# A change to a kernel

A Trainium2 kernel in raw Bass for eight cores. Each change is traced through the code before it is run; then its result is given, and at the end why.

## The inputs

From the reference program:

~~~python
kernel_name = 'mk_adaln_d1_jaxref_r8_4d2b70'
~~~

The reference program's inputs, by name, type and shape, before any split over the cores:

~~~text
L0_attn_x: float32 [8, 512, 128]
L0_attn_Wqkv: float32 [384, 128]
L0_attn_Wg: float32 [16, 128]
L0_attn_bg: float32 [16]
L0_attn_Wb: float32 [16, 128]
L0_attn_bb: float32 [16]
L0_attn_Wout: float32 [128, 128]
L0_ffn_norm1_w: float32 [128]
L0_ffn_norm2_w: float32 [128]
L0_ffn_wq: float32 [128, 128]
L0_ffn_wk: float32 [128, 128]
L0_ffn_wv: float32 [128, 128]
L0_ffn_wo: float32 [128, 128]
L0_ffn_router_w: float32 [128, 8]
L0_ffn_sh_gate: float32 [128, 256]
L0_ffn_sh_up: float32 [128, 256]
L0_ffn_sh_down: float32 [256, 128]
L0_ffn_e_gate: float32 [8, 128, 256]
L0_ffn_e_up: float32 [8, 128, 256]
L0_ffn_e_down: float32 [8, 256, 128]
L0_c: float32 [8, 128]
L0_wmod: float32 [128, 768]
~~~

## The kernel

This version passes the check below. Parts that the changes do not touch are left out, as marked.

~~~python
from contextlib import ExitStack
import concourse.bass as bass
from concourse import mybir
F32 = mybir.dt.float32
BF16 = mybir.dt.bfloat16
F32R = mybir.dt.float32r
ALU = mybir.AluOpType
ACT = mybir.ActivationFunctionType
AX = mybir.AxisListType.X
AXY = mybir.AxisListType.XY
P = 128
def adaln_block(nc, x, c, wmod, w_in, w_out, biases, w_attn, w_rout, norms, w_experts, out):
    T, D = x.shape
    H = (w_in.shape[1] - 3 * D) // 2
    DH = D // H
# ... lines 16 to 18 left out
    NF = FF // P
    NE = E + 1
    LN_EPS, RMS_EPS, L2_EPS = 1e-5, 1e-6, 1e-12
    SCALE = float(DH) ** -0.5
    assert D == P and NT * P == T
    NSEG = P // H
    L = T // NSEG
    C = DH
    N = L // C
    R = 2 * DH
    HALF = N // 2
    WARM_START = 14
# ... lines 31 to 40 stand in the diff
    KPART = (0, 1, 2, 0, 1, 0)
    ROWS = DH * len(QPART)
    MROWS = 3
    NP = H // 2
    HT, TPH = T // 2, NT // 2
    NU = 2 * TPH
    PLACED = 3
    GP = 3
    GC = DH + 1
    NM = NE * NF
    LAG = 8
    NGU = 4
# ... lines 53 to 57 left out
    with top:
        def sem(name):
            return top.enter_context(nc.semaphore(name))
        def sb(name, shape, dt=F32, stack=top):
            return stack.enter_context(nc.sbuf_tensor(name, shape, dt))
        psum = top.enter_context(nc.psum_tensor("psum", [P, 8, 512], F32))
        def bank(i):
            return psum[:, i, :]
        x_tok = sb("x_tok", [P, NT, D])
        rows = sb("rows", [P, 4, D])
        ident = sb("ident", [P, P])
# ... lines 69 to 102 left out
        s_gates = sem("modulation_guarded")
        s_cols = sem("modulation_columns")
        s_stats = sem("ln_statistics")
        s_var = sem("ln_variances")
        s_rstd = sem("roots")
        s_xn = sem("x_normalised")
        s_xnT = sem("x_transposed")
        s_hT = sem("h_modulated")
        s_proj = sem("projected")
        s_qkv_act = sem("projection_out_act")
        s_qkv_dve = sem("projection_out_dve")
        s_lanes = sem("lanes_transposed")
# ... lines 115 to 126 stand in the diff
        s_qss = sem("q_squares_summed")
        s_kk = sem("key_products")
        s_kks = sem("key_products_summed")
        s_lm = sem("late_columns_scaled")
# ... lines 131 to 136 stand in the diff
        s_rhs = sem("pool_right_hand_sides")
        s_wz = sem("chunk_rows_solved")
        s_tb = sem("transfer_products")
        s_vz = sem("value_right_hand_sides")
        s_tbs = sem("transfers_summed")
        s_tbo = sem("transfers_out")
        s_qg = sem("q_decayed")
        s_pp = sem("output_factor_products")
        s_pps = sem("output_factors_summed")
        s_py = sem("output_factors_out")
        s_state = sem("states")
        s_op = sem("output_products")
# ... lines 149 to 163 left out
        s_vch = sem("vector_chain")
# ... lines 165 to 167 left out
        with ExitStack() as gdn:
            def gb(name, shape, dt=F32):
                return sb(name, shape, dt, gdn)
            c_col = gb("c_col", [P, 1])
            c_silu = gb("c_silu", [P, 1])
            c_wide = gb("c_wide", [P, P])
            wmod_sb = gb("wmod_sb", [P, 6 * D])
            bias_sb = gb("bias_sb", [P, 2])
            scale_shift = gb("scale_shift", [P, 2])
            gb_sign = gb("gb_sign", [P, 1])
            xn = gb("xn", [P, NT, D])
            hT = gb("hT", [P, T])
            PPS = sum(N * (C - j) * R for j in range(C))
            early = gb("projections_then_products", [P, PPS])
            qkv = early[0:L, 0:3 * NSEG * D].rearrange("p (s g d) -> p s g d", s=3, g=NSEG)
            gates = early[0:L, 3 * NSEG * D:3 * NSEG * D + 2 * NSEG * H].rearrange("p (s g h) -> p s g h", s=2, g=NSEG)
            pp, at = [], 0
            for j in range(C):
                size = N * (C - j) * R
                pp.append(early[:, at:at + size].rearrange("p (n i r) -> p n i r", n=N, r=R))
                at += size
            sq = gb("sq", [P, 2, DH, L])
# ... lines 190 to 201 stand in the diff
            kd = gb("kd", [P, N, C, DH])
            qg = gb("qg", [P, N, C, DH])
            gdiag = gb("gdiag", [P, N, DH, R])
            amp = gb("amp", [P, DH, N, C, C])
            oprod = amp[:, :, :, :, :].rearrange("p d n i j -> p (d n i j)")[:, 0:NO * C * R * DH].rearrange("p (b k i r) -> p b k i r", b=NO, i=C, r=R)
            tb = gb("tb", [P, 2, C, HALF, DH, R])
            TB = C * HALF * R * DH
            tb0 = tb[:, 0].rearrange("p i n k r -> p (i n k r)")
            o16 = tb0[:, 0:L * R].rearrange("p (t r) -> p t r", r=R)
            tok16 = tb0[0:L, L * R:L * R + 2 * NSEG * D].rearrange("p (i s h d) -> p i s h d", i=2, s=NSEG, h=H)
            rT = tb0[:, L * R + 2 * NSEG * D:L * R + 2 * NSEG * D + T]
            tb1 = tb[:, 1].rearrange("p i n k r -> p (i n k r)")
            SS, SD = (NSEG - 1) * DH * DH, (NSEG - 1) * D
            bpick = tb1[:, 0:SS].rearrange("p (s j k) -> p s j k", j=DH, k=DH)
            mseg = tb1[:, SS:2 * SS].rearrange("p (s j k) -> p s j k", j=DH, k=DH)
            sx = tb1[:, 2 * SS:2 * SS + SD].rearrange("p (s h k) -> p s h k", h=H, k=DH)
            sbd = tb1[:, 2 * SS + SD:2 * SS + 2 * SD].rearrange("p (s c) -> p s c", c=D)
            assert L * R + 2 * NSEG * D + T <= TB and 2 * SS + 2 * SD <= TB
            py = gb("py", [P, N, C, R])
# ... lines 221 to 232 stand in the diff
            rep = gb("rep", [P, NSEG, H, DH])
            head_mask = gb("head_mask", [P, H])
            row_mask = gb("row_mask", [P, DH])
            cprod = gb("cprod", [P, NSEG - 1, DH, DH + 1])
            start = gb("start", [P, NSEG, DH])
        ffn = top.enter_context(ExitStack())
        def fb(name, shape, dt=F32):
            return sb(name, shape, dt, ffn)
        qs = fb("qs", [P, NP, T], BF16)
        ks = fb("ks", [P, NP, T], BF16)
        w_hi = fb("w_hi", [P, NE, 2 * FF], F32R)
        w_lo = fb("w_lo", [P, NE, 2 * FF], F32R)
# ... lines 245 to 260 left out
        after = ex[:, :, :, :].rearrange("p b k t -> p (b k t)")
# ... lines 262 to 446 left out
        def _(sp):
# ... lines 448 to 454 left out
            sp.dma_start(norm_w[:, :], norms).then_inc(s_wf, 16)
# ... lines 456 to 458 left out
            def store(i, first, n, part, broadcast, ready, value):
                sp.wait_ge(ready, value)
                src = parts[PLACED * 2 * DH:P, i, part:part + 1, :] if broadcast else parts[PLACED * 2 * DH:P, i, part:part + n, :]
                if broadcast and n > 1:
                    src = src.broadcast_to([P - PLACED * 2 * DH, n, T])
# ... lines 464 to 498 left out
        def _(pool):
            done = [0]
            def link(ins):
                done[0] += 1
                ins.then_inc(s_pch, 1)
                pool.wait_ge(s_pch, done[0])
            link(pool.memset(ident[:, :], 0.0))
            link(pool.affine_select(out=ident[:, :], in_=ident[:, :], compare_op=ALU.not_equal, fill=1.0, base=0,
                                    pattern=[[-1, P]], channel_multiplier=1))
            pool.sem_inc(s_ident, 1)
# ... lines 509 to 517 left out
                link(pool.tensor_tensor(above[:, 0:n], src, eps_wide[:, small, 0:n], ALU.add))
                pool.tensor_tensor(dst, above[:, 0:n], minus_half[:, 0:n], ALU.pow).then_inc(s_to, 1)
            root(s_var, NT, mv[:, :, 1], 0, rstd[:, :], s_rstd)
            link(pool.memset(head_mask[:, :], 1.0))
            link(pool.affine_select(out=head_mask[:, :], in_=head_mask[:, :], compare_op=ALU.is_ge, fill=0.0, base=0,
                                    pattern=[[-DH, H]], channel_multiplier=1))
            link(pool.affine_select(out=head_mask[:, :], in_=head_mask[:, :], compare_op=ALU.is_ge, fill=0.0, base=DH - 1,
                                    pattern=[[DH, H]], channel_multiplier=-1))
            link(pool.memset(gdiag[:, :, :, :], 0.0))
            link(pool.memset(sprod[:, 1:N, DH:R, :, DH:DH + 1], 0.0))
            link(pool.tensor_copy(rep[:, :, :, :], ident[:, :].rearrange("p (s h) -> p s h", s=NSEG).unsqueeze(3).broadcast_to([P, NSEG, H, DH])))
            pool.sem_inc(s_mask, 1)
            pool.wait_ge(s_gates, 1)
# ... lines 531 to 556 stand in the diff
                                   am[:, :, j:C, j:j + 1].broadcast_to([P, N, C - j, R]), ALU.mult).then_inc(s_pp, 1)
            link(pool.memset(place[:, :, :, :, :], 0.0))
            heads = ident[:, 0:PLACED * 2 * DH].rearrange("p (j g d) -> p j g d", g=2, d=DH)
            for i, plan in enumerate((QPART, KPART)):
                for r, part in enumerate(plan):
                    dst = place[:, i, part].rearrange("p j (g c) -> p j g c", g=2)[:, :, :, r:ROWS:len(QPART)]
                    pool.tensor_copy(dst, heads).then_inc(s_place, 1)
            for n in range(1, N):
                pool.wait_ge(s_py, 1 + n // HALF)
                pool.wait_ge(s_state, n)
                if n > NO:
                    pool.wait_ge(s_ops_step, n - NO)
                pool.tensor_tensor(oprod[:, n % NO], py[:, n, :, DH:R].rearrange("p i k -> p k i").unsqueeze(3).broadcast_to([P, DH, C, R]),
                                   sh[:, n].rearrange("p r k -> p k r").unsqueeze(2).broadcast_to([P, DH, C, R]), ALU.mult).then_inc(s_op, 1)
# ... lines 571 to 578 left out
            pool.sem_inc(s_rows_set, 1)
# ... lines 580 to 607 left out
            for kind, a, b in order:
# ... lines 609 to 617 left out
                elif kind == "block_residual":
                    mine = slice(a * TPH, (a + 1) * TPH)
                    pool.wait_ge(s_x3, (a + 1) * TPH)
                    link(pool.tensor_tensor(t512[:, mine, :], x3[:, mine, :], rows[:, 3, :].unsqueeze(1).broadcast_to([P, TPH, D]), ALU.mult))
# ... lines 622 to 625 left out
        def _(act):
# ... lines 627 to 633 left out
            act.activation(hT[:, :], bank(2), ACT.Identity, scale=scale_shift[:, 1:2], bias=scale_shift[:, 0:1]).then_inc(s_hT, 1)
            act.wait_ge(s_mod, 2)
            act.activation(rows[:, :, :].rearrange("p j d -> p (j d)"), bank(0), ACT.Copy).then_inc(s_rows, 1)
            act.activation(pause[:, :], scale_shift[:, 0:1], ACT.Sigmoid)
            act.wait_ge(s_gproj, 1)
            act.activation(gates[:, :, :, :].rearrange("p s g h -> p g s h"),
                           psum[0:L, NSEG - 1, 0:NSEG * 2 * H].rearrange("p (g s h) -> p g s h", g=NSEG, s=2), ACT.Copy).then_inc(s_graw, 1)
            act.wait_ge(s_glanes, 1)
            for i in range(2):
                act.activation(gl[:, i, :], bank(6)[:, i * L:(i + 1) * L], ACT.Sigmoid, bias=bias_sb[:, i:i + 1]).then_inc(s_gates_out, 1)
            for g in (0, 2):
                act.wait_ge(s_proj, g + 1)
# ... lines 646 to 666 stand in the diff
                at = f * HALF
                if f == 0:
                    act.activation(sh[:, 1], src[:, 0].rearrange("p k r -> p r k"), ACT.Copy).then_inc(s_tbo, 1)
                lo = 1 - f
                act.activation(sprod[:, at + lo:at + HALF, 0:DH, :, DH], src[:, lo:, :, 0:DH].rearrange("p n k r -> p n r k"), ACT.Copy).then_inc(s_tbo, 1)
                act.wait_ge(s_pps, f + 1)
                act.activation(py[:, at:at + HALF].rearrange("p n i r -> p (n i r)"), bank(2 + f), ACT.Copy).then_inc(s_py, 1)
            act.wait_ge(s_ops_step, HALF - 1)
            act.activation(o16[:, 0:L // 2, :].rearrange("p t r -> p (t r)"), bank(4), ACT.Copy).then_inc(s_o16, 1)
            act.wait_ge(s_ends, 1)
            act.activation(mseg[:, :, :, :].rearrange("p s j k -> p s (j k)"),
                           psum[:, 6:8, :].rearrange("p b (s c) -> p (b s) c", c=P)[:, 0:NSEG - 1, DH * DH:P], ACT.Copy).then_inc(s_mseg, 1)
            act.wait_ge(s_ops_step, N - 1)
            act.activation(o16[:, L // 2:L, :].rearrange("p t r -> p (t r)"), bank(5), ACT.Copy).then_inc(s_o16, 1)
            def by_token_out(turn, g):
                act.wait_ge(s_t1, turn + 1)
                dst = tok16[:, g // 2, :, :, 4 * (g % 2):4 * (g % 2) + 4].rearrange("t s h r -> t r (s h)")
                act.activation(dst, psum[0:L, g, :].rearrange("t (r c) -> t r c", r=4), ACT.Copy).then_inc(s_tok, 1)
# ... lines 685 to 687 left out
            act.activation(rT[:, :], bank(6), ACT.Copy).then_inc(s_rT, 1)
            act.wait_ge(s_sxT, 1)
            act.activation(sbd[:, 0:4].rearrange("p s c -> p (s c)"), bank(4), ACT.Copy).then_inc(s_sbd_act, 1)
            act.wait_ge(s_op_all, 1)
            act.activation(oT[:, :], bank(7), ACT.Copy).then_inc(s_oT, 1)
            for i in range(2):
                act.wait_ge(s_stats2, 2 * i + 2)
                act.activation(x_tok[:, 2 * i:2 * i + 2, :].rearrange("p t d -> p (t d)"), bank(4 + i)[:, 0:2 * D], ACT.Copy).then_inc(s_x1, 1)
            act.wait_ge(s_wf, 16 * NWF)
            act.activation(norm_w[:, :], norm_w[:, :], ACT.Copy, scale=float(D) ** 0.5).then_inc(s_normw, 1)
            act.wait_ge(s_normw, 1)
            for tt in range(NT):
                act.wait_ge(s_xf, tt + 1)
                act.activation(t512[:, tt, :], xf[:, tt, :], ACT.Square, accum_out=sums[:, tt:tt + 1]).then_inc(s_rms, 1)
            act.activation(pause[:, :], eps_wide[:, 0, 0:1], ACT.Exp)
            act.wait_ge(s_xrT, 2)
            act.activation(hTf[:, 0:T // 2], bank(6)[:, 0:T // 2], ACT.Copy, scale=norm_w[:, 0:1]).then_inc(s_hTf, 1)
            for i in range(2):
                act.wait_ge(s_qk, i + 1)
                act.activation(parts[:, i, 0, :], bank(3 + i), ACT.Copy).then_inc(s_p1, 1)
            for i in range(2):
                act.wait_ge(s_rest, i + 1)
                act.activation(parts[:, i, 1, :], rest[:, i, :], ACT.Copy).then_inc(s_p2, 1)
            def placed_q(p):
                u = ("place_q", p, 0)
                act.wait_ge(s_ring, place_of[u] + 1)
                act.activation(qs[:, p, :], ring_bank(u), ACT.Copy).then_inc(s_rel_act, 1)
# ... lines 715 to 719 left out
            def maxima_out(w):
# ... lines 721 to 724 left out
                act.activation(mrows[:, w % 2, :], ring_bank(u)[:, 0:HT], ACT.Copy).then_inc(s_rel_act, 1)
# ... lines 726 to 730 left out
            def weighted(g):
# ... lines 732 to 736 left out
                act.activation(ct[:, g % 2, :], bank(7)[:, 0:HT], ACT.Copy).then_inc(s_ct, 1)
            def weights_high(e):
                act.wait_ge(s_we[e % 2], 16 * (e // 2 + 1))
                act.activation(w_hi[:, e, :], w_raw[:, e % 2, :], ACT.Copy).then_inc(s_whi, 1)
            def context_rows_out(h):
                u = ("context_rows", h, 0)
                act.wait_ge(s_ring, place_of[u] + 1)
                act.activation(ctxT[:, half_of(h)], ring_bank(u)[:, 0:HT], ACT.Copy).then_inc(s_rel_act, 1)
            def squares(h):
                for tt in tiles(h):
                    act.wait_ge(s_x3, tt + 1)
                    act.activation(t512[:, tt, :], x3[:, tt, :], ACT.Square, accum_out=sums[:, tt:tt + 1]).then_inc(s_rms2, 1)
            def h2_rows_out(h):
                u = ("h2_rows", h, 0)
                act.wait_ge(s_ring, place_of[u] + 1)
                act.activation(h2T[:, half_of(h)], ring_bank(u)[:, 0:HT], ACT.Copy, scale=norm_w[:, 1:2]).then_inc(s_rel_act, 1)
                act.wait_ge(*released(u))
                act.activation(h2_hi[:, half_of(h)], h2T[:, half_of(h)], ACT.Copy).then_inc(s_h2hi, 1)
# ... lines 755 to 757 left out
            for kind, a, b in order:
# ... lines 759 to 784 left out
                elif kind == "down_out":
                    act.wait_ge(s_dn, (a + 1) * NM)
                    src = ring_bank(second_down) if a else bank(7)
                    act.activation(dT[:, half_of(a)], src[:, 0:HT], ACT.Copy, scale=gb_col[:, 0:1]).then_inc(s_dT, 1)
        @block.vector
        def _(dve):
            count = [0]
            def link(ins):
                count[0] += 1
                ins.then_inc(s_vch, 1)
                dve.wait_ge(s_vch, count[0])
            link(dve.memset(dm[:, :, :, :], 0.0))
            link(dve.memset(dm[:, :, :, :].rearrange("p n i j -> p n (i j)")[:, :, 0:C * C:C + 1], 1.0))
            dve.wait_ge(s_ident, 1)
            link(dve.tensor_copy(ident_bf[:, :], ident[:, :]))
            link(dve.tensor_reduce(row_mask[:, :], ident[:, :].rearrange("p (h v) -> p v h", v=DH), AX, ALU.add))
            link(dve.tensor_reduce(ones_rows[:, :], ident[:, :].rearrange("p (g c) -> p g c", g=2)[:, :, ROWS:ROWS + MROWS], AXY, ALU.add))
            quarters = [ident[:, 2 * f * 32:2 * (f + 1) * 32].rearrange("p (g c) -> p g c", g=2)[:, :, 0:GP * GC].rearrange("p g (j c) -> p j g c", j=GP) for f in range(2)]
# ... lines 803 to 810 left out
            dve.tensor_copy(c_wide[:, :], c_silu[:, 0:1].broadcast_to([P, P])).then_inc(s_wide, 1)
# ... lines 812 to 818 left out
            dve.sem_inc(s_cols, 1)
            link(dve.tensor_copy(gb_col[:, :], bank(1)[:, 2:3]))
            dve.sem_inc(s_cols, 1)
            dve.wait_ge(s_rows, 1)
            for g, sign in ((rows[:, 0, :], tmp[:, 0:D]), (rows[:, 3, :], tmp[:, 0:D]), (gb_col[:, :], gb_sign[:, :])):
                link(dve.tensor_scalar(sign, g, 0.0, 2.0, ALU.is_ge, ALU.mult))
                link(dve.scalar_tensor_tensor(g, g, -1.0, g, ALU.mult, ALU.max))
                link(dve.tensor_scalar(g, g, 0.25, None, ALU.max))
                link(dve.scalar_tensor_tensor(g, sign, -1.0, g, ALU.add, ALU.mult))
            link(dve.tensor_scalar(rows[:, 2, :], rows[:, 2, :], 1.0, None, ALU.add))
            dve.sem_inc(s_gates, 1)
            dve.wait_ge(s_gates_out, 2)
            a, bt = (gl[:, i, :].rearrange("p (n i) -> p n i", i=C) for i in range(2))
            flat = dm[:, :, :, :].rearrange("p n i j -> p n (i j)")
# ... lines 833 to 872 stand in the diff
            dve.wait_ge(s_rhs, 2)
            dve.wait_ge(s_kks, 1)
            for j in range(KK_NEAR):
                scaled(j)
            dve.sem_inc(s_wz, 1)
            dve.wait_ge(s_kdp, 1)
            for j in range(C):
                for f in range(2):
                    half = slice(f * HALF, (f + 1) * HALF)
                    dve.tensor_tensor(tb[:, f, j], wz[:, half, j, :].unsqueeze(2).broadcast_to([P, HALF, DH, R]),
                                      kd_psum[:, half, j, :].unsqueeze(3).broadcast_to([P, HALF, DH, R]), ALU.mult).then_inc(s_tb, 1)
                if j < C - 1:
                    m = C - 1 - j
                    t4 = solve_tmp[:, 0:N * m * R].rearrange("p (n i r) -> p n i r", n=N, r=R)
                    link(dve.tensor_tensor(t4, wz[:, :, j:j + 1, :].broadcast_to([P, N, m, R]),
                                           column(lm_psum, j).unsqueeze(3).broadcast_to([P, N, m, R]), ALU.mult))
                    link(dve.tensor_tensor(wz[:, :, j + 1:C, :], wz[:, :, j + 1:C, :], t4, ALU.subtract))
                    dve.sem_inc(s_wz, 1)
                if j == 0:
                    dve.wait_ge(s_kks, 2)
# ... lines 893 to 898 stand in the diff
            for n in range(1, N):
                if n in (1, HALF):
                    dve.wait_ge(s_tbo, 2 if n == 1 else 3)
                link(dve.tensor_tensor(sprod[:, n, :, :, 0:DH], sh[:, n].unsqueeze(2).broadcast_to([P, R, DH, DH]),
                                       transfer[n // HALF][:, n % HALF, :, DH:R].unsqueeze(1).broadcast_to([P, R, DH, DH]), ALU.mult))
                link(dve.tensor_reduce(sh[:, n + 1], sprod[:, n], AX, ALU.add))
                dve.sem_inc(s_state, 1)
            dve.wait_ge(s_rep, 1)
            ends = psum[:, 6:8, :].rearrange("p b (s v k) -> p (b s) v k", v=R, k=DH)
            link(dve.tensor_tensor(bpick[:, :, :, :], ends[:, 0:NSEG - 1, 0:DH, :].rearrange("p s v k -> p s k v"),
                                   row_mask[:, :].unsqueeze(1).unsqueeze(1).broadcast_to([P, NSEG - 1, DH, DH]), ALU.mult))
            dve.sem_inc(s_ends, 1)
# ... lines 911 to 913 left out
            for s in range(1, NSEG - 1):
                link(dve.tensor_tensor(cprod[:, s, :, 0:DH], start[:, s:s + 1, :].broadcast_to([P, DH, DH]),
                                       mseg[:, s].rearrange("p j k -> p k j"), ALU.mult))
                link(dve.tensor_reduce(start[:, s + 1, :], cprod[:, s], AX, ALU.add))
            link(dve.tensor_tensor(sx[:, :, :, :], start[:, 1:NSEG, :].unsqueeze(2).broadcast_to([P, NSEG - 1, H, DH]),
                                   head_mask[:, :].unsqueeze(1).unsqueeze(3).broadcast_to([P, NSEG - 1, H, DH]), ALU.mult))
            dve.sem_inc(s_sx, 1)
            dve.wait_ge(s_sxT, 2)
            dve.tensor_copy(sbd[:, 4:NSEG - 1].rearrange("p s c -> p (s c)"), bank(5)[:, 0:(NSEG - 5) * P]).then_inc(s_sbd_dve, 1)
            def row_of(j):
                return rows[:, j, :].unsqueeze(1).broadcast_to([P, NT, D])
# ... lines 925 to 970 left out
            def context(g):
# ... lines 972 to 976 left out
                link(dve.reciprocal(rc[:, :, 0:n], got[:, :, :, DH]))
                mine = ctx[:, h * TPH:(h + 1) * TPH, 2 * first * DH:(2 * first + n) * DH]
                link(dve.tensor_tensor(mine.rearrange("p t (h d) -> p t h d", d=DH),
                                       got[:, :, :, 0:DH], rc[:, :, 0:n].unsqueeze(3).broadcast_to([P, TPH, n, DH]), ALU.mult))
                dve.sem_inc(s_rel_dve, 1)
                dve.sem_inc(s_ctx, 1)
            def residual(h):
# ... lines 984 to 989 left out
                dve.sem_inc(s_rel_dve, 1)
# ... lines 991 to 997 left out
            def wide(i):
                return r1[:, i, :].unsqueeze(2).broadcast_to([P, TPH, E])
# ... lines 1000 to 1002 left out
            def best_logit(h):
# ... lines 1004 to 1008 left out
                dve.sem_inc(s_rel_dve, 1)
# ... lines 1010 to 1012 left out
            def second_logit():
                link(dve.scalar_tensor_tensor(rt[:, 3], rt[:, 2], -3e38, less, ALU.mult, ALU.add))
                link(dve.tensor_reduce(second, rt[:, 3], AX, ALU.max))
                dve.sem_inc(s_lgm, 1)
            def find_second():
                link(dve.tensor_tensor(rt[:, 4], rt[:, 3], second.unsqueeze(2).broadcast_to([P, TPH, E]), ALU.is_equal))
# ... lines 1019 to 1023 left out
            def exponents(h):
                dve.wait_ge(s_lge, h + 1)
                link(dve.tensor_scalar(th[:, 1], th[:, 0], -1.0, 1.0, ALU.mult, ALU.add))
                link(dve.reciprocal(th[:, 1], th[:, 1]))
                link(dve.scalar_tensor_tensor(th[:, 2], th[:, 0], 1.0, th[:, 1], ALU.add, ALU.mult))
            def difference():
                link(dve.tensor_reduce(r1[:, 2, :], th[:, 2, 0:TPH * E].rearrange("p (t e) -> p t e", e=E), AX, ALU.add))
                link(dve.reciprocal(r1[:, 2, :], r1[:, 2, :]))
                link(dve.scalar_tensor_tensor(r1[:, 4, :], th[:, 2, TPH * E:], 1.0, r1[:, 2, :], ALU.subtract, ALU.mult))
                dve.sem_inc(s_dd, 1)
            def combine(h):
# ... lines 1035 to 1037 left out
                dve.sem_inc(s_cm, 1)
            def combine_out(h):
# ... lines 1040 to 1044 left out
                dve.sem_inc(s_rel_dve, 1)
                dve.sem_inc(s_cmT, 1)
# ... lines 1047 to 1102 left out
        def _(pe):
            def keep_warm(n, dst, rhs):
                for _ in range(n):
                    pe.matmul(dst, ident[:, :], rhs, start=True, stop=True)
            pe.wait_ge(s_ident, 1)
            keep_warm(WARM_START, bank(3)[:, 0:P], ident[:, :])
            for tt in range(NT):
                pe.wait_ge(s_xn, tt + 1)
                last = pe.transpose(bank(2)[:, tt * P:(tt + 1) * P], xn[:, tt, :], ident[:, :])
# ... lines 1112 to 1114 left out
            for i, j in enumerate((0, 1, 5)):
                last = pe.matmul(bank(1)[:, i:i + 1], wmod_sb[:, j * D:(j + 1) * D], c_silu[:, 0:1], start=(i == 0), stop=True, skip_group_check=True)
# ... lines 1117 to 1119 left out
            keep_warm(WARM_H, bank(3)[:, 0:P], ident[:, :])
            pe.wait_ge(s_w, 16 * NWA)
            pe.wait_ge(s_hT, 1)
            for s in range(NSEG):
                last = pe.matmul(psum[0:L, NSEG - 1, s * 2 * H:(s + 1) * 2 * H], hT[:, s * L:(s + 1) * L], w_in_sb[:, 3 * D:3 * D + 2 * H],
                                 start=(s == 0), stop=True, skip_group_check=True)
            last.then_inc(s_gproj, 1)
            for s in range(NSEG):
                if s == 2:
                    pe.wait_ge(s_graw, 1)
                    for i in range(2):
                        last = pe.transpose(bank(6)[:, i * L:(i + 1) * L], gates[:, i].rearrange("p s h -> p (s h)"), ident[0:L, 0:L])
# ... lines 1132 to 1138 left out
                last = pe.matmul(psum[0:L, s, 0:3 * D], hT[:, s * L:(s + 1) * L], w_in_sb[:, 0:3 * D], start=True, stop=True)
                if s % 2:
                    last.then_inc(s_proj, 1)
            pe.wait_ge(s_qkv_act, 2)
            pe.wait_ge(s_qkv_dve, 2)
            def lanes_of(b, comp):
                for d in range(DH):
                    src = qkv[:, comp].rearrange("p s (h d) -> p d (s h)", d=DH)[:, d, :]
                    last = pe.transpose(bank(b)[:, d * L:(d + 1) * L], src, ident[0:L, 0:L])
                last.then_inc(s_lanes, 1)
            lanes_of(0, 1)
            lanes_of(1, 0)
# ... lines 1151 to 1180 stand in the diff
                        last.then_inc(s_tbs, 1)
            def output_factor(f, j):
                half = slice(f * HALF, (f + 1) * HALF)
                dst = bank(2 + f).rearrange("p (n i r) -> p n i r", n=HALF, r=R)
# ... lines 1185 to 1190 stand in the diff
                    pe.matmul(dst[:, :, :, DH:R], ident[:, :], qg[:, half], start=False, stop=True, skip_group_check=True).then_inc(s_pps, 1)
            factors = iter(range(C))
            for i in range(C):
                transfer_term(i)
                for _ in range(FACTORS_AFTER[i]):
                    output_factor(0, next(factors))
            for j in range(C):
                output_factor(1, j)
            def own_outputs(f):
# ... lines 1200 to 1206 stand in the diff
                    pe.matmul(dst[:, 0:C, DH:R], ident[:, :], own[:, 0:C, DH:R], start=False, stop=False, skip_group_check=True)
            def outputs(n):
                f, at = n // HALF, n % HALF * C
                dst = bank(4 + f).rearrange("p (t r) -> p t r", r=R)[:, at:at + C, :]
                pe.wait_ge(s_op, n)
                for k in range(DH):
                    last = pe.matmul(dst, ident[:, :], oprod[:, n % NO, k], start=False, stop=(k == DH - 1), skip_group_check=True)
                last.then_inc(s_ops_step, 1)
            for n in range(1, N - 1):
                if n in (1, HALF):
                    own_outputs(n // HALF)
                outputs(n)
            pe.wait_ge(s_mask, 1)
            pe.wait_ge(s_state, N)
            for s in range(NSEG - 1):
                last = pe.matmul(bank(6 + s // 4)[:, s % 4 * P:(s % 4 + 1) * P], rep[:, s].rearrange("p h v -> p (h v)"),
                                 sh[:, N].rearrange("p r k -> p (r k)"), start=(s % 4 == 0), stop=True, skip_group_check=True)
# ... lines 1224 to 1226 left out
            for g in (2, 3, 0, 1):
                for r in range(4):
                    last = pe.transpose(psum[0:L, g, r * P:(r + 1) * P], o16[:, :, 4 * g + r], ident[:, :])
                last.then_inc(s_t1, 1)
            pe.wait_ge(s_mseg, 1)
            for i, b, done in ((1, 6, 2), (0, 7, 4)):
                pe.wait_ge(s_tok, done)
                for s in range(NSEG):
                    last = pe.matmul(bank(b)[:, s * L:(s + 1) * L], tok16[:, i, s].rearrange("p h d -> p (h d)"), ident[0:L, 0:L],
                                     is_transpose=True, start=(s == 0), stop=True, skip_group_check=True)
                last.then_inc(s_t2, 1)
            pe.wait_ge(s_sx, 1)
            for s in range(NSEG - 1):
                last = pe.transpose(bank(4 + s // 4)[:, s % 4 * P:(s % 4 + 1) * P], sx[:, s].rearrange("p h k -> p (h k)"), ident[:, :])
# ... lines 1241 to 1243 left out
            for s in range(1, NSEG):
# ... lines 1245 to 1248 left out
                last = pe.matmul(bank(7)[:, s * L:(s + 1) * L], sbd[:, s - 1, :], rT[:, s * L:(s + 1) * L], start=False, stop=True, skip_group_check=True)
# ... lines 1250 to 1252 left out
            for i in range(2):
                pe.matmul(bank(4 + i)[:, 0:2 * D], ident[:, :], x_tok[:, 2 * i:2 * i + 2, :].rearrange("p t d -> p (t d)"), start=True, stop=False, skip_group_check=True)
            def by_token(b, lhsT, rhs, n=D):
                for tt in range(NT):
                    last = pe.matmul(bank(b)[:, tt * n:(tt + 1) * n], lhsT[:, tt * P:(tt + 1) * P], rhs, start=(tt == 0), stop=True, skip_group_check=True)
                return last
            pe.wait_ge(s_oT, 1)
            for tt in range(NT):
                dst = bank(4 + tt // 2)[:, tt % 2 * D:(tt % 2 + 1) * D]
                pe.matmul(dst, oT[:, tt * P:(tt + 1) * P], w_out_sb[:, :], start=False, stop=True, skip_group_check=True).then_inc(s_ao, 1)
            pe.wait_ge(s_var2, NT)
            keep_warm(WARM_NORM, bank(2), oT[:, :])
            for tt in range(NT):
                pe.wait_ge(s_xr, tt + 1)
                pe.transpose(bank(6 + tt // 2)[:, tt % 2 * P:(tt % 2 + 1) * P], xr[:, tt, :], ident[:, :]).then_inc(s_xrT, 1)
# ... lines 1268 to 1286 left out
            def scores(w, i):
# ... lines 1288 to 1297 left out
                if w == 0 and i == TPH * 2 - 1:
                    keep_warm(WARM_SCORES, bank(7)[:, 0:HT], oT[:, 0:HT])
                tt, g = h * TPH + i // 2, i % 2
                pe.matmul(dst, qs[head(g), p, tt * P:(tt + 1) * P], ks[head(g), p, :], start=True, stop=True, tile_position=(64 * g, 0)).then_inc(s_ring, 1)
            def maxima(w):
                dst = take(("maxima", w, 0))
                pe.wait_ge(s_mpart, w + 1)
                for tt in range(TPH):
                    last = pe.matmul(dst[:, tt * P:(tt + 1) * P], mpad[:, w % 2, tt, :], ident_bf[:, :], start=(tt == 0), stop=True, skip_group_check=True)
                last.then_inc(s_ring, 1)
            def shifted(w, j):
# ... lines 1309 to 1317 left out
                for i in range(2):
                    kt = 2 * j + i
                    for g in range(2):
                        last = pe.matmul(bank(3 + 2 * (n % 2) + g)[:, half_of(i)], ks[head(g), p, kt * P:(kt + 1) * P], qs[head(g), p, half_of(h)],
                                         start=True, stop=True, tile_position=(64 * g, 0), skip_group_check=True)
# ... lines 1323 to 1336 left out
            def contexts(g):
# ... lines 1338 to 1340 left out
                for tt in range(TPH):
                    last = pe.matmul(dst[:, tt * n:(tt + 1) * n], ct[:, g % 2, tt * P:(tt + 1) * P], gather[:, :, :, :].rearrange("p j g c -> p (j g c)"),
                                     start=(tt == 0), stop=True, skip_group_check=True)
                last.then_inc(s_ring, 1)
            def transposed(u, src, h):
                dst = take(u)
                for i, tt in enumerate(tiles(h)):
                    last = pe.transpose(dst[:, i * P:(i + 1) * P], src[:, tt, :], ident[:, :])
                last.then_inc(s_ring, 1)
            def projected(u, lhsT, rhs, h, n):
                dst = take(u)
                for i, tt in enumerate(tiles(h)):
                    last = pe.matmul(dst[:, i * n:(i + 1) * n], lhsT[:, tt * P:(tt + 1) * P], rhs, start=(i == 0), stop=True, skip_group_check=True)
                last.then_inc(s_ring, 1)
            def exactly(dst, w, rhs_hi, rhs_lo, start, stop):
                e, columns = w
                pe.matmul(dst, w_hi[:, e, columns], rhs_hi, start=start, stop=False, skip_group_check=True)
                pe.matmul(dst, w_lo[:, e, columns], rhs_hi, start=False, stop=False, skip_group_check=True)
                return pe.matmul(dst, w_hi[:, e, columns], rhs_lo, start=False, stop=stop, skip_group_check=True)
# ... lines 1360 to 1375 left out
            def down(u):
# ... lines 1377 to 1385 left out
                pe.matmul(dst[:, 0:HT], w_down[:, u % NM // NF, at:at + P], hid[:, u % NH, :], start=(u % NM == 0), stop=(u % NM == NM - 1), skip_group_check=True).then_inc(s_dn, 1)
                if u == NM:
                    pe.sem_inc(s_ring, 1)
            for kind, a, b in order:
# ... lines 1390 to 1414 left out
                elif kind == "combine_rows":
                    pe.wait_ge(s_cm, a + 1)
                    pe.transpose(take(u)[0:TPH * E, 0:P], comb[:, :, :].rearrange("p t e -> p (t e)"), ident[:, :]).then_inc(s_ring, 1)
# ... lines 1418 to 1421 left out
                elif kind == "block_out":
                    pe.wait_ge(s_dT, a + 1)
                    dst = take(u)
                    for i, tt in enumerate(tiles(a)):
                        last = pe.transpose(dst[:, i * P:(i + 1) * P], dT[:, tt * P:(tt + 1) * P], ident[:, :])
# ... lines 1427 to 1432 left out
def kernel(L0_attn_x, L0_attn_Wqkv, L0_attn_Wg, L0_attn_bg, L0_attn_Wb, L0_attn_bb, L0_attn_Wout,
# ... lines 1434 to 1446 left out
    norms = arr(np.stack([arr(L0_ffn_norm1_w), arr(L0_ffn_norm2_w)], axis=1))
# ... lines 1448 to 1453 left out
    shared = {"wmod": arr(L0_wmod), "w_in": w_in, "w_out": arr(arr(L0_attn_Wout).T), "biases": biases, "w_attn": w_attn,
              "w_rout": arr(L0_ffn_router_w), "norms": norms, "w_experts": w_experts}
# ... lines 1456 to 1461 left out
~~~

## The check

Each version is built for the chip and then run in the instruction-level simulator with its race detector on. The run must end, and the outputs must be finite and agree with the reference within bounds. A version can fail by a data race, a semaphore race, a deadlock, NaN or inf, wrong values, a read of memory that it has not written, or a refusal by the build. The simulator fills memory that was never written with NaN and refuses most reads of bytes that still belong to an earlier tile.

## Change 1, to the kernel above

~~~diff
--- before.py
+++ after.py
@@ -31,10 +31,8 @@
     WARM_H = 1
     WARM_SCORES = 1
     WARM_NORM = 4
-    DIAGONALS_AT = 5
     KK_NEAR = 2
-    WARM_KK = 2
-    FACTORS_AFTER = (0, 0, 1, 1, 2, 1, 1, 2)
+    FACTORS_AFTER = (0, 0, 0, 0, 0, 1, 1, 6)
     assert sum(FACTORS_AFTER) == C
     NO = 4
     QPART = (0, 0, 0, 1, 1, 2)
@@ -115,12 +113,12 @@
         s_sq = sem("squares")
         s_qraw = sem("q_lanes_out")
         s_gates_out = sem("gates")
-        s_ss = sem("squares_summed")
-        s_norm = sem("norms")
-        s_rnorm = sem("inverse_norms")
+        s_inverse = sem("inverse_square_sums")
+        s_root = sem("inverse_norms")
+        s_kscaled = sem("key_row_factors")
+        s_qscaled = sem("query_row_factors")
         s_decay = sem("decays")
-        s_kn = sem("k_normalised")
-        s_knp = sem("k_normalised_in_psum")
+        s_kraw = sem("k_lanes_out")
         s_gproj = sem("gates_projected")
         s_graw = sem("raw_gates_out")
         s_glanes = sem("gate_lanes_transposed")
@@ -131,6 +129,7 @@
         s_kd = sem("k_decayed")
         s_kdp = sem("k_decayed_in_psum")
         s_gdiag = sem("chunk_decay_diagonal")
+        s_gdp = sem("chunk_decay_diagonal_in_psum")
         s_amp = sem("qk_products")
         s_ams = sem("qk_summed")
         s_amc = sem("qk_copied")
@@ -190,12 +189,17 @@
             ss = gb("ss", [P, 2, L])
             gl = gb("gl", [P, 2, L])
             q_raw = gb("q_raw", [P, DH, L])
-            qn = gb("qn", [P, DH, L])
-            kn = gb("kn", [P, DH, L])
+            k_raw = gb("k_raw", [P, DH, L])
+            inverse = gb("inverse", [P, 2, L])
+            roots = gb("roots", [P, 2, L])
+            bts = gb("bts", [P, L])
+            btr = gb("btr", [P, L])
+            gq = gb("gq", [P, N, C])
             dm = gb("dm", [P, N, C, C])
             bdm = gb("bdm", [P, N, C, C])
             gm = gb("gm", [P, N, C])
-            bgm = gb("bgm", [P, N, C])
+            bgs = gb("bgs", [P, N, C])
+            dmq = gb("dmq", [P, N, C, C])
             am = gb("am", [P, N, C, C])
             tmp = gb("tmp", [P, D])
             wz = gb("wz", [P, N, C, R])
@@ -221,12 +225,13 @@
             pairs_at = [N * sum(C - 1 - i for i in range(j)) for j in range(C)]
             PAIRS, NEAR = pairs_at[C - 1], pairs_at[KK_NEAR]
             kkp = tb1[:, TB - DH * PAIRS:TB].rearrange("p (d c) -> p d c", d=DH)
-            kn_psum = bank(0).rearrange("p (d n i) -> p d n i", d=DH, i=C)
+            k_psum = bank(0).rearrange("p (d n i) -> p d n i", d=DH, i=C)
+            q_sums = bank(7)[:, 0:L]
             def column(flat, j):
                 return flat[:, pairs_at[j]:pairs_at[j + 1]].rearrange("p (n i) -> p n i", n=N)
             lm_psum = bank(5)[:, 256:256 + PAIRS]
             solve_tmp = psum[:, 6:8, :].rearrange("p b c -> p (b c)")
-            kd_psum = bank(3).rearrange("p (n i k) -> p n i k", n=N, k=DH)
+            kd_psum = bank(4).rearrange("p (n i k) -> p n i k", n=N, k=DH)
             transfer = [bank(f).rearrange("p (n k r) -> p n k r", n=HALF, r=R) for f in range(2)]
             sprod = gb("sprod", [P, N, R, DH, DH + 1])
             sh = gb("sh", [P, N + 1, R, DH])
@@ -531,26 +536,29 @@
             pool.wait_ge(s_wo, 16)
             link(pool.tensor_tensor(w_out_sb[:, :], w_out_sb[:, :], rows[:, 0, :], ALU.mult))
             n3 = "p d (n i) -> p n i d"
-            q4, k4 = (t[:, :, :].rearrange("p d (n i) -> p d n i", i=C) for t in (qn, kn))
+            q4, k4 = (t[:, :, :].rearrange("p d (n i) -> p d n i", i=C) for t in (q_raw, k_raw))
+            def over_rows(t):
+                return t.rearrange("p (n i) -> p n i", i=C).unsqueeze(3)
             pool.wait_ge(s_decay, 1)
-            pool.tensor_tensor(bdm[:, :, :, :], dm[:, :, :, :], gl[:, 1, :].rearrange("p (n i) -> p n i", i=C).unsqueeze(3).broadcast_to([P, N, C, C]), ALU.mult).then_inc(s_rhs, 1)
             diagonal = gdiag[:, :, :, :].rearrange("p n k r -> p n (k r)")[:, :, DH:DH * R:R + 1]
             pool.tensor_copy(diagonal, gm[:, :, C - 1:C].broadcast_to([P, N, DH])).then_inc(s_gdiag, 1)
-            pool.wait_ge(s_kn, 1)
-            pool.tensor_tensor(wz[:, :, :, DH:R], kn[:, :, :].rearrange(n3, i=C),
-                               bgm[:, :, :].unsqueeze(3).broadcast_to([P, N, C, DH]), ALU.mult).then_inc(s_rhs, 1)
-            pool.tensor_tensor(kd[:, :, :, :], kn[:, :, :].rearrange(n3, i=C),
+            pool.wait_ge(s_kraw, 1)
+            pool.tensor_tensor(kd[:, :, :, :], k_raw[:, :, :].rearrange(n3, i=C),
                                dm[:, :, C - 1, :].unsqueeze(3).broadcast_to([P, N, C, DH]), ALU.mult).then_inc(s_kd, 1)
+            pool.wait_ge(s_kscaled, 1)
+            pool.tensor_tensor(bdm[:, :, :, :], dm[:, :, :, :], over_rows(bts[:, :]).broadcast_to([P, N, C, C]), ALU.mult).then_inc(s_rhs, 1)
+            pool.tensor_tensor(wz[:, :, :, DH:R], k_raw[:, :, :].rearrange(n3, i=C),
+                               bgs[:, :, :].unsqueeze(3).broadcast_to([P, N, C, DH]), ALU.mult).then_inc(s_rhs, 1)
             pool.wait_ge(s_qraw, 1)
-            pool.wait_ge(s_rnorm, 1)
-            link(pool.tensor_tensor(qn[:, :, :], q_raw[:, :, :], ss[:, 1, :].unsqueeze(1).broadcast_to([P, DH, L]), ALU.mult))
             for d in range(DH):
                 pool.tensor_tensor(amp[:, d], q4[:, d].unsqueeze(3).broadcast_to([P, N, C, C]),
                                    k4[:, d].unsqueeze(2).broadcast_to([P, N, C, C]), ALU.mult).then_inc(s_amp, 1)
-            pool.tensor_tensor(qg[:, :, :, :], qn[:, :, :].rearrange(n3, i=C),
-                               gm[:, :, :].unsqueeze(3).broadcast_to([P, N, C, DH]), ALU.mult).then_inc(s_qg, 1)
+            pool.wait_ge(s_qscaled, 1)
+            link(pool.tensor_tensor(dmq[:, :, :, :], dm[:, :, :, :], over_rows(roots[:, 1, :]).broadcast_to([P, N, C, C]), ALU.mult))
+            pool.tensor_tensor(qg[:, :, :, :], q_raw[:, :, :].rearrange(n3, i=C),
+                               gq[:, :, :].unsqueeze(3).broadcast_to([P, N, C, DH]), ALU.mult).then_inc(s_qg, 1)
             pool.wait_ge(s_amc, 1)
-            link(pool.tensor_tensor(am[:, :, :, :], am[:, :, :, :], dm[:, :, :, :], ALU.mult))
+            link(pool.tensor_tensor(am[:, :, :, :], am[:, :, :, :], dmq[:, :, :, :], ALU.mult))
             for j in range(C):
                 pool.wait_ge(s_wz, j + 1)
                 pool.tensor_tensor(pp[j][:, :, :, :], wz[:, :, j:j + 1, :].broadcast_to([P, N, C - j, R]),
@@ -646,21 +654,24 @@
                 act.activation(qkv[:, :, 2 * g:2 * g + 2, :].rearrange("p s g d -> p g s d"),
                                psum[0:L, 2 * g:2 * g + 2, 0:3 * D].rearrange("p g (s d) -> p g s d", s=3), ACT.Copy).then_inc(s_qkv_act, 1)
             act.activation(pause[:, :], eps_wide[:, 0, 0:1], ACT.Sqrt)
-            for i in range(2):
-                act.wait_ge(s_lanes, i + 1)
-                act.activation(sq[:, i].rearrange("p d t -> p (d t)"), bank(i), ACT.Square).then_inc(s_sq, 1)
-            act.wait_ge(s_ss, 1)
-            act.activation(ss[:, 0, :], ss[:, 0, :], ACT.Sqrt).then_inc(s_norm, 1)
+            act.wait_ge(s_lanes, 1)
+            act.activation(k_raw[:, :, :].rearrange("p d t -> p (d t)"), bank(0), ACT.Copy).then_inc(s_kraw, 1)
+            act.activation(sq[:, 0].rearrange("p d t -> p (d t)"), bank(0), ACT.Square).then_inc(s_sq, 1)
+            act.wait_ge(s_lanes, 2)
+            act.activation(sq[:, 1].rearrange("p d t -> p (d t)"), bank(1), ACT.Square).then_inc(s_sq, 1)
             act.activation(q_raw[:, :, :].rearrange("p d t -> p (d t)"), bank(1), ACT.Copy).then_inc(s_qraw, 1)
-            act.wait_ge(s_kn, 1)
-            act.activation(bank(0), kn[:, :, :].rearrange("p d t -> p (d t)"), ACT.Copy).then_inc(s_knp, 1)
-            act.wait_ge(s_ss, 2)
-            act.activation(ss[:, 1, :], ss[:, 1, :], ACT.Sqrt).then_inc(s_norm, 1)
-            act.wait_ge(s_vz, 1)
             act.wait_ge(s_kd, 1)
             act.activation(kd_psum, kd[:, :, :, :], ACT.Copy).then_inc(s_kdp, 1)
+            act.wait_ge(s_inverse, 1)
+            act.activation(roots[:, 0, :], inverse[:, 0, :], ACT.Sqrt).then_inc(s_root, 1)
+            act.wait_ge(s_gdiag, 1)
+            act.wait_ge(s_kk, 2)
+            for f in range(2):
+                act.activation(bank(f), gdiag[:, f * HALF:(f + 1) * HALF].rearrange("p n k r -> p (n k r)"), ACT.Copy).then_inc(s_gdp, 1)
+            act.wait_ge(s_inverse, 2)
+            act.activation(roots[:, 1, :], inverse[:, 1, :], ACT.Sqrt).then_inc(s_root, 1)
             act.wait_ge(s_ams, 1)
-            act.activation(am[:, :, :, :].rearrange("p n i j -> p (n i j)"), bank(4), ACT.Copy).then_inc(s_amc, 1)
+            act.activation(am[:, :, :, :].rearrange("p n i j -> p (n i j)"), bank(3), ACT.Copy).then_inc(s_amc, 1)
             for f in range(2):
                 act.wait_ge(s_tbs, f + 1)
                 src = transfer[f]
@@ -833,40 +844,40 @@
             for k in range(1, C):
                 link(dve.tensor_tensor(flat[:, :, k * C:C * C:C + 1], flat[:, :, (k - 1) * C:(C - 1) * C:C + 1], a[:, :, k:C], ALU.mult))
             link(dve.tensor_tensor(gm[:, :, :], dm[:, :, :, 0], a[:, :, 0:1].broadcast_to([P, N, C]), ALU.mult))
-            link(dve.scalar_tensor_tensor(bgm[:, :, :], gm[:, :, :], -1.0, bt, ALU.mult, ALU.mult))
             dve.sem_inc(s_decay, 1)
             for g in (1, 3):
                 dve.wait_ge(s_proj, g + 1)
                 dve.tensor_copy(qkv[:, :, 2 * g:2 * g + 2, :].rearrange("p s g d -> p g s d"),
                                 psum[0:L, 2 * g:2 * g + 2, 0:3 * D].rearrange("p g (s d) -> p g s d", s=3)).then_inc(s_qkv_dve, 1)
+            k4 = k_raw[:, :, :].rearrange("p d (n i) -> p d n i", i=C)
+            def key_products(j):
+                link(dve.tensor_tensor(kkp[:, :, pairs_at[j]:pairs_at[j + 1]].rearrange("p d (n i) -> p d n i", n=N),
+                                       k4[:, :, :, j + 1:C], k_psum[:, :, :, j:j + 1].broadcast_to([P, DH, N, C - 1 - j]), ALU.mult))
+            def by_chunk(t):
+                return t.rearrange("p (n i) -> p n i", i=C)
+            dve.wait_ge(s_kraw, 1)
+            for j in range(KK_NEAR):
+                key_products(j)
+            dve.sem_inc(s_kk, 1)
             dve.wait_ge(s_sq, 1)
             link(dve.tensor_reduce(ss[:, 0, :], sq[:, 0].rearrange("p d t -> p t d"), AX, ALU.add))
             link(dve.tensor_scalar(ss[:, 0, :], ss[:, 0, :], L2_EPS * L2_EPS, None, ALU.max))
-            dve.sem_inc(s_ss, 1)
+            link(dve.reciprocal(inverse[:, 0, :], ss[:, 0, :]))
+            dve.sem_inc(s_inverse, 1)
+            link(dve.tensor_tensor(by_chunk(bts[:, :]), bt, by_chunk(inverse[:, 0, :]), ALU.mult))
+            link(dve.scalar_tensor_tensor(bgs[:, :, :], gm[:, :, :], -1.0, by_chunk(bts[:, :]), ALU.mult, ALU.mult))
+            dve.sem_inc(s_kscaled, 1)
+            for j in range(KK_NEAR, C - 1):
+                key_products(j)
+            dve.sem_inc(s_kk, 1)
+            dve.wait_ge(s_root, 1)
+            link(dve.tensor_tensor(by_chunk(btr[:, :]), bt, by_chunk(roots[:, 0, :]), ALU.mult))
             dve.wait_ge(s_lanes, 3)
             link(dve.tensor_tensor(wz[:, :, :, 0:DH], bank(3).rearrange("p (d n i) -> p n i d", d=DH, i=C),
-                                   bt.unsqueeze(3).broadcast_to([P, N, C, DH]), ALU.mult))
+                                   by_chunk(btr[:, :]).unsqueeze(3).broadcast_to([P, N, C, DH]), ALU.mult))
             dve.sem_inc(s_vz, 1)
-            dve.wait_ge(s_norm, 1)
-            link(dve.reciprocal(ss[:, 0, :], ss[:, 0, :]))
-            link(dve.tensor_tensor(kn[:, :, :], bank(0).rearrange("p (d t) -> p d t", d=DH), ss[:, 0, :].unsqueeze(1).broadcast_to([P, DH, L]), ALU.mult))
-            dve.sem_inc(s_kn, 1)
             dve.wait_ge(s_qss, 1)
-            link(dve.tensor_scalar(ss[:, 1, :], bank(2)[:, 0:L], L2_EPS * L2_EPS, None, ALU.max))
-            dve.sem_inc(s_ss, 1)
-            k4 = kn[:, :, :].rearrange("p d (n i) -> p d n i", i=C)
-            for j in range(C - 1):
-                m = C - 1 - j
-                if j == 1:
-                    dve.wait_ge(s_norm, 2)
-                    link(dve.reciprocal(ss[:, 1, :], ss[:, 1, :]))
-                    dve.sem_inc(s_rnorm, 1)
-                    dve.wait_ge(s_knp, 1)
-                one = (kn_psum if j else k4)[:, :, :, j:j + 1]
-                link(dve.tensor_tensor(kkp[:, :, pairs_at[j]:pairs_at[j + 1]].rearrange("p d (n i) -> p d n i", n=N),
-                                       k4[:, :, :, j + 1:C], one.broadcast_to([P, DH, N, m]), ALU.mult))
-                if j in (KK_NEAR - 1, C - 2):
-                    dve.sem_inc(s_kk, 1)
+            link(dve.tensor_scalar(ss[:, 1, :], q_sums, L2_EPS * L2_EPS, None, ALU.max))
             def scaled(j):
                 summed = bank(5) if j < KK_NEAR else bank(2)
                 link(dve.tensor_tensor(column(lm_psum, j), column(summed, j), bdm[:, :, j + 1:C, j], ALU.mult))
@@ -893,6 +904,12 @@
                     for late in range(KK_NEAR, C - 1):
                         scaled(late)
                     dve.sem_inc(s_lm, 1)
+                    link(dve.reciprocal(inverse[:, 1, :], ss[:, 1, :]))
+                    dve.sem_inc(s_inverse, 1)
+                if j == 1:
+                    dve.wait_ge(s_root, 2)
+                    link(dve.tensor_tensor(gq[:, :, :], gm[:, :, :], by_chunk(roots[:, 1, :]), ALU.mult))
+                    dve.sem_inc(s_qscaled, 1)
             dve.wait_ge(s_tbo, 1)
             dve.wait_ge(s_mask, 1)
             dve.sem_inc(s_state, 1)
@@ -1151,30 +1168,22 @@
             lanes_of(3, 2)
             pe.wait_ge(s_sq, 2)
             for d in range(DH):
-                last = pe.matmul(bank(2)[:, 0:L], ident[:, :], sq[:, 1, d, :], start=(d == 0), stop=(d == DH - 1))
+                last = pe.matmul(q_sums, ident[:, :], sq[:, 1, d, :], start=(d == 0), stop=(d == DH - 1))
             last.then_inc(s_qss, 1)
-            keep_warm(WARM_KK, bank(7), hT[:, :])
             for g, (dst, columns) in enumerate(((bank(5), slice(0, NEAR)), (bank(2), slice(NEAR, PAIRS)))):
                 pe.wait_ge(s_kk, g + 1)
-                if g:
-                    pe.wait_ge(s_ss, 2)
                 for d in range(DH):
                     last = pe.matmul(dst[:, columns], ident[:, :], kkp[:, d, columns], start=(d == 0), stop=(d == DH - 1))
                 last.then_inc(s_kks, 1)
-            def decay_diagonals():
-                pe.wait_ge(s_gdiag, 1)
-                pe.wait_ge(s_kk, 2)
-                pe.wait_ge(s_qraw, 1)
-                for f in range(2):
-                    pe.matmul(bank(f), ident[:, :], gdiag[:, f * HALF:(f + 1) * HALF].rearrange("p n k r -> p (n k r)"), start=True, stop=False, skip_group_check=True)
+            pe.wait_ge(s_vz, 1)
             for d in range(DH):
-                if d == DIAGONALS_AT:
-                    decay_diagonals()
                 pe.wait_ge(s_amp, d + 1)
-                last = pe.matmul(bank(4), ident[:, :], amp[:, d].rearrange("p n i j -> p (n i j)"), start=(d == 0), stop=(d == DH - 1), skip_group_check=True)
+                last = pe.matmul(bank(3), ident[:, :], amp[:, d].rearrange("p n i j -> p (n i j)"), start=(d == 0), stop=(d == DH - 1), skip_group_check=True)
             last.then_inc(s_ams, 1)
             def transfer_term(i):
                 for f in range(2):
+                    if i == 0:
+                        pe.wait_ge(s_gdp, f + 1)
                     pe.wait_ge(s_tb, 2 * i + f + 1)
                     last = pe.matmul(bank(f), ident[:, :], tb[:, f, i].rearrange("p n k r -> p (n k r)"), start=False, stop=(i == C - 1), skip_group_check=True)
                     if i == C - 1:
@@ -1185,6 +1194,7 @@
                 pe.wait_ge(s_pp, j + 1)
                 if j == 0:
                     pe.wait_ge(s_lm, 1)
+                    pe.wait_ge(s_amc, 1)
                 pe.matmul(dst[:, :, j:C, :], ident[:, :], pp[j][:, half], start=(j == 0), stop=False, skip_group_check=True)
                 if j == C - 1:
                     pe.wait_ge(s_qg, 1)
@@ -1200,7 +1210,7 @@
                 own = py[:, f * HALF:(f + 1) * HALF].rearrange("p n i r -> p (n i) r")
                 pe.wait_ge(s_py, f + 1)
                 if f == 0:
-                    pe.wait_ge(s_amc, 1)
+                    pe.wait_ge(s_tb, 2 * C)
                 dst = bank(4 + f).rearrange("p (t r) -> p t r", r=R)
                 pe.matmul(dst[:, :, 0:DH], ident[:, :], own[:, :, 0:DH], start=True, stop=False, skip_group_check=True)
                 if f == 0:
~~~

### Trace

1. The hunks in order.
- Constants: `DIAGONALS_AT` and `WARM_KK` go, and `FACTORS_AFTER` becomes (0,0,0,0,0,1,1,6).
- Semaphores: `s_ss`, `s_norm`, `s_rnorm`, `s_kn`, `s_knp` go. `s_inverse`, `s_root`, `s_kscaled`, `s_qscaled`, `s_kraw`, `s_gdp` come.
- Buffers: `qn`, `kn`, `bgm` go. `k_raw`, `inverse`, `roots`, `bts`, `btr`, `gq`, `bgs`, `dmq` come.
- Views: `k_psum` is bank 0, `q_sums` is bank 7 columns 0:L, and `kd_psum` moves from bank 3 to bank 4.
- Pool: products use raw q and k, and the scaling moves into `bdm`, `bgs`, `dmq`, `gq`.
- ACT: copies k out of bank 0, squares bank 0, roots the inverses, writes `gdiag` into banks 0 and 1, and reads qk sums from bank 3.
- DVE: key products start at `s_kraw`, then inverses, scales, `wz` and `gq`.
- PE: q sums go to bank 7 and qk sums to bank 3. The diagonal matmuls go, and waits on `s_vz`, `s_gdp`, `s_amc`, `s_tb` come.

2. Sizes. `bank(0)` viewed as (d, n, i) with `DH*L` = 512, `L = T // NSEG` and `C = DH` fits H=16, DH=C=8, NSEG=8, L=64, N=8, R=16, HALF=4, T=512. PAIRS = 8·28 = 224 and NEAR = 8·13 = 104. The new factor counts sum to 0+1+1+6 = 8 = C, so the assert holds. Per-partition growth is 960 floats added less 512 for `qn`, about 1.8 KB; the total cannot be formed from the printed lines.

3. Scaling algebra. Could the raw vectors change the result? `bts` is beta/|k|², so `bdm` scales raw k·k products correctly and `bgs` scales raw k rows. `btr` is beta/|k|, which leaves each `wz` row divided by |k|, and raw `kd` supplies the missing |k|. Queries receive 1/|q| through `dmq` and `gq`. The clamp 1e-24 keeps the reciprocal finite. The algebra closes.

4. Waits, followed for a cycle. ACT gives `s_kraw` after `s_lanes` 1. Pool then gives `s_kd`, and ACT gives `s_kdp`. DVE gives `s_kk` 1, `s_inverse` 1, `s_kscaled`, `s_kk` 2, then waits `s_root` 1. ACT's root precedes its wait on `s_kk` 2, so that pair is not circular. At j=0 DVE gives `s_inverse` 2; at j=1 it waits `s_root` 2. ACT reaches the second root after `s_gdp`, which needs only `s_gdiag` and `s_kk` 2. Pool gets `s_qscaled` after that, and `s_amc` follows PE's eight amp matmuls, which need only `s_vz` and `s_amp`. Factors run after transfer terms 5, 6 and 7; DVE's `tb` does not wait for a factor. No cycle is found.

5. Moved banks. Bank 4 held projection segment 4, read by ACT at g=2 before ACT's own later write of `kd_psum`, and `pe.wait_ge(s_qkv_act, 2)` follows that read. PE returns to bank 4 in `own_outputs(0)` after `pe.wait_ge(s_tb, 2 * C)`, so all 16 DVE reads have completed. Bank 3 held the value lanes; PE overwrites them after `pe.wait_ge(s_vz, 1)`. Factors for f=1 use bank 3 after `pe.wait_ge(s_amc, 1)`. Bank 7's q sums are read on DVE after `s_qss`, before `solve_tmp` is written on the same queue through a linked chain. These close.

6. Bank 0 while keys leave it. ACT issues:
`act.activation(k_raw..., bank(0), ACT.Copy).then_inc(s_kraw, 1)`
`act.activation(sq[:, 0]..., bank(0), ACT.Square).then_inc(s_sq, 1)`
No wait stands between them. DVE issues `dve.wait_ge(s_kraw, 1)` and then `key_products(0)`, whose second operand is `k_psum[:, :, :, j:j + 1]`, also bank 0 on all 128 partitions. Is the Square ordered against that read? DVE waits `s_sq` 1 only after both near products. `s_kraw` says that the Copy is done, nothing about the Square. ACT's Square of 512 elements therefore runs while DVE reads the same bank.

7. Does a pair of reads matter? The Trainium skill's PSUM page says that two engines on one bank and quadrant at once collide, ScalarE read with VectorE read included, returning wrong data. Elsewhere the kernel orders such a pair: `act.wait_ge(s_ends, 1)` holds ACT's `mseg` read of banks 6 and 7 behind DVE's `bpick` read of those banks, though the columns differ. The removed code had DVE read bank 0 only after `s_norm`, which followed both Squares. The new overlap is an unordered bank conflict. It is the ordinary schedule, since DVE is released exactly when the Square starts.

8. Rest of bank 0. The later products (j = 2 to 6) read it before `s_kk` 2, and ACT's `gdiag` write waits `s_kk` 2. These are ordered.

9. `gdiag` seed. ACT writes banks 0 and 1, and `transfer_term(0)` uses `start=False`. Which written-bits are set? The last PE writes there are eight `pe.transpose` calls per bank in `lanes_of`. The PSUM page says that a `first_mm` write clears the whole bank's bits and that ACT writes never set them. If each transpose starts its own group, only columns 448:512 keep the bit, and term 0 overwrites the seed elsewhere. The chunk decay is then lost for most of the transfer matrix. The later tok16 transposes are written as `is_transpose=True, start=(s == 0)` before accumulation in bank 7, which suggests that the plain form does clear. The default itself is not printed. The removed matmul with `start=True` set the seed safely.

10. Operand legality. Each key product has one PSUM tensor and one SBUF tensor, and `k_raw` is complete at `s_kraw`. Pool touches only SBUF operands. ACT writes fp32 into PSUM. `roots`, `inverse`, `btr` and `gq` each have a writer ordered before the first reader. These close.

11. Weighing. Two faults stand. The bank 0 overlap of ACT's Square with DVE's key products comes first and nothing orders it. The lost seed in banks 0 and 1 comes later and would give finite wrong values if the conflict were not reported. The forecast is a PSUM bank conflict counted as a data race, with wrong values as the alternative.

Verdict before the run: it fails with a data race (chance of passing: 7 in 100).

### Result

The version failed with a data race.

~~~text
PsumBankConflict: PSUM bank conflict (core 0): DVE READ(psum) and the earlier Activation READ(psum) both use PSUM bank 0, partitions 0-31, and nothing orders them: the earlier instruction is Activation instruction #14 and engine DVE is only synchronized with Activation instructions through #13.
Prior Instruction I-567 : ACT Activation out=[dt.float32@sq_set:[[1024, 128], [1, 512]]] in=[dt.float32@psum_set:[[4096, 128], [1, 512]], 0, 1, 0] func=ActivationFunctionType.Square  update:S[squares]++1
Current Instruction I-1020 : DVE TensorTensor wait:S[k_lanes_out]>=1 out=[dt.float32@tb_set+6400:[[8192, 128], [224, 8], [1, 56]]] in=[dt.float32@k_raw_set+1:[[512, 128], [8, 64], [1, 7]], dt.float32@psum_set:[[4096, 128], [8, 64], [0, 7]]] op=AluOpType.mult  update:S[vector_chain]++1
~~~

## Trying a fix

Steps 6 and 7 found it: I-567 is Activation #14, the key Square; I-1020, the first near product, waits only `s_kraw`, which proves #13. Square can read `k_raw` instead, keeping DVE's early start. Step 9's likely seed loss is mended by opening each lanes bank once.

~~~diff
--- before.py
+++ after.py
@@ -657,5 +657,6 @@
             act.wait_ge(s_lanes, 1)
             act.activation(k_raw[:, :, :].rearrange("p d t -> p (d t)"), bank(0), ACT.Copy).then_inc(s_kraw, 1)
-            act.activation(sq[:, 0].rearrange("p d t -> p (d t)"), bank(0), ACT.Square).then_inc(s_sq, 1)
+            act.wait_ge(s_kraw, 1)
+            act.activation(sq[:, 0].rearrange("p d t -> p (d t)"), k_raw[:, :, :].rearrange("p d t -> p (d t)"), ACT.Square).then_inc(s_sq, 1)
             act.wait_ge(s_lanes, 2)
             act.activation(sq[:, 1].rearrange("p d t -> p (d t)"), bank(1), ACT.Square).then_inc(s_sq, 1)
@@ -1162,5 +1163,6 @@
                 for d in range(DH):
                     src = qkv[:, comp].rearrange("p s (h d) -> p d (s h)", d=DH)[:, d, :]
-                    last = pe.transpose(bank(b)[:, d * L:(d + 1) * L], src, ident[0:L, 0:L])
+                    last = pe.matmul(bank(b)[:, d * L:(d + 1) * L], src, ident[0:L, 0:L],
+                                     is_transpose=True, start=(d == 0), stop=True, skip_group_check=True)
                 last.then_inc(s_lanes, 1)
             lanes_of(0, 1)
~~~

Square now touches only SBUF, behind its own `s_kraw` wait, so bank 0 has one reader when the key products run. The transposes leave all 512 columns of banks 0 and 1 marked written, so `transfer_term(0)` adds to the `gdiag` seed. No count or space changes. The remaining risk is a moved bank or a wait in left-out lines that the first report hid. Chance of passing: 74 in 100.

The patched version failed with a data race.

~~~text
RaceCondition: Single-core race (core 0)
WRITE(psum) without proper synchronization with prior op READ(psum) which is Activation instruction #16, but this WRITE is only synchronized with Activation instructions through #14.
Prior Instruction I-571 : ACT Activation out=[dt.float32@q_raw_set:[[512, 128], [1, 512]]] in=[dt.float32@psum_set+512:[[4096, 128], [1, 512]], 0, 1, 0] func=ActivationFunctionType.Copy  update:S[q_lanes_out]++1
Current Instruction I-579 : ACT Activation out=[dt.float32@psum_set+512:[[4096, 128], [1, 512]]] in=[dt.float32@gdiag_set+512:[[1024, 128], [1, 512]], 0, 1, 0] func=ActivationFunctionType.Copy  update:S[chunk_decay_diagonal_in_psum]++1
~~~

### A second try, on top of the first

The first bank 0 conflict is gone, and a race that it hid now shows; the run has not yet judged the seed patch. I-571 is Activation #16, the `q_raw` Copy reading bank 1. I-579 is the `f == 1` `gdiag` Copy writing bank 1. Counting from the key Copy #13, the squares are #14 and #15. The waits before I-579 reach `s_kk` 2, and DVE gave that count after `s_sq` 1, hence #14. Nothing proves #16, and queue order is no proof of completion. The change moved this write from PE, whose removed `decay_diagonals` held `pe.wait_ge(s_qraw, 1)`, to ACT and dropped that wait. A `s_qraw` wait on ACT before the seed loop supplies it and covers both bank 1 reads. Bank 0's reader #13 and bank 4's earlier reader are already covered, through `s_kraw` and `s_qkv_act`.

~~~diff
--- before.py
+++ after.py
@@ -667,4 +667,5 @@
             act.activation(roots[:, 0, :], inverse[:, 0, :], ACT.Sqrt).then_inc(s_root, 1)
             act.wait_ge(s_gdiag, 1)
+            act.wait_ge(s_qraw, 1)
             act.wait_ge(s_kk, 2)
             for f in range(2):
~~~

`s_qraw` reaches 1 when #16 completes, and that Copy stands ahead of the new wait in ACT's queue, so no cycle arises and the bank 1 write is ordered after both reads. PE's transfer terms still wait for `s_gdp`. Later bank reuses recount as ordered. The seed's accumulation and any dependency in left-out lines remain untested, which keeps the chance below certainty. Chance of passing: 80 in 100.

The patched version passed the check.

The run confirms that the wait on `s_qraw` removes the bank 1 report and that all patches together pass, though not on a chip. Reading `k_raw` instead of bank 0 cures the first fault, and the wait on `s_qraw` cures the second; that wait gives up no part of the change, since its Copy stands earlier in ACT's queue. Step 9's seed loss, which the first try calls likely, rests on an unprinted default. The need of the `lanes_of` hunk is unproven.

## Why change 1 failed

The Trainium skill's PSUM page decides the first fault: ScalarE and VectorE reads of one bank and quadrant collide. It measured error status and mostly wrong data on trn2, so a run on a chip would be spoiled whenever the reads overlap. Before the change DVE had passed its wait for `s_sq` 1, the key Square's own count, before its first bank 0 read.

The second fault has another rule: the check wants a write ordered after an earlier read of the same bytes even when one engine issues both. Being later in the queue does not satisfy it; a wait fed by the increment of that read, or of a later compute instruction on the reading engine, does. The count from #16 covers #15's read in that way. Before the change bank 1's seed was a PE matmul behind `s_qraw`.

The trace in hindsight. The forecast was right. Steps 6 and 7 decided it, and steps 6, 7 and 8 hold as written for bank 0. Recounting gives 224 and 104 for the pairs, 448 floats of net growth and 16 `tb` reads, as stated.

Step 11's "Two faults stand" does not match what the runs reported. The second fault they showed was ACT's own unordered read and write of bank 1, which no step asked about. The lost seed was never reported: step 9 made it conditional on an unprinted default of `pe.transpose`, and the first try changed those transposes before any run could judge it. The patched version therefore proves the seed neither lost nor safe without that hunk.

To carry over. When a change lets a second engine start on a PSUM bank as soon as one read of it signals, check that the signal or another wait orders every read of the same bank and quadrant by the first engine against the second engine's accesses, including a read issued after the signalling one. When it moves a write to another engine, carry over the waits that ordered the write after earlier reads of those bytes, unless another wait already does so, even if the new engine issued the reads itself.
